# A change to a kernel

A Trainium2 kernel in raw Bass. Each change is traced through the code before it is run; then its result is given, and at the end why.

## The inputs

From the reference program:

~~~python
kernel_name = 'mk_adj_resnorm_d1_adj_r2_368dfd'
_drawn_inputs = setup_inputs
def setup_inputs(seed: int=0):
    np.random.seed(seed)
    _w = jnp.asarray
    def _rec_inputs():
        import jax
        import jax.numpy as jnp
        _gk = jax.random.key(seed)
        x = -0.0005963 + 1.001 * jax.random.normal(jax.random.fold_in(_gk, 1), (2048, 256), jnp.float32)
        _a = jax.random.bernoulli(jax.random.fold_in(_gk, 2), 0.0078125, (2048, 2048))
        _a = jnp.logical_or(_a, jnp.swapaxes(_a, -1, -2))
        _a = jnp.logical_or(_a, jnp.eye(2048, dtype=bool))
        _af = _a.astype(jnp.float32)
        adj = _af
        return (x, adj)
    x, adj = _rec_inputs()
    def _L0_gnn_setup():
        import jax, jax.numpy as jnp
        import numpy as np
        N = 3072
        D_IN = 256
        D_OUT = 256
        DENSITY = 0.005
        key = jax.random.key(seed)
        ks = jax.random.split(key, 12)
        x = jax.random.normal(ks[0], (N, D_IN), dtype=jnp.float32)
        adj_a = (jax.random.uniform(ks[1], (N, N)) < DENSITY).astype(jnp.float32)
        adj_b = (jax.random.uniform(ks[2], (N, N)) < DENSITY).astype(jnp.float32)
        W_sa = jax.random.normal(ks[3], (D_IN, D_OUT), dtype=jnp.float32) * (1.414 / np.sqrt(D_IN + D_OUT))
        a_sa = jax.random.normal(ks[4], (1, 2 * D_OUT), dtype=jnp.float32) * (1.414 / np.sqrt(1 + 2 * D_OUT))
        stdv = 1.0 / np.sqrt(D_OUT)
        W_gcnb = jax.random.uniform(ks[5], (D_IN, D_OUT), minval=-stdv, maxval=stdv, dtype=jnp.float32)
        b_gcnb = jax.random.uniform(ks[6], (D_OUT,), minval=-stdv, maxval=stdv, dtype=jnp.float32)
        s = 1.0 / np.sqrt(2 * D_IN)
        Wa = jax.random.uniform(ks[7], (1, 2 * D_IN), minval=-s, maxval=s, dtype=jnp.float32)
        ba = jax.random.uniform(ks[8], (1,), minval=-s, maxval=s, dtype=jnp.float32)
        Wb = jax.random.uniform(ks[9], (1, 2 * D_IN), minval=-s, maxval=s, dtype=jnp.float32)
        bb = jax.random.uniform(ks[10], (1,), minval=-s, maxval=s, dtype=jnp.float32)
        return {'x': x, 'adj_a': adj_a, 'adj_b': adj_b, 'W_sa': W_sa, 'a_sa': a_sa, 'W_gcnb': W_gcnb, 'b_gcnb': b_gcnb, 'Wa': Wa, 'ba': ba, 'Wb': Wb, 'bb': bb}
    _L0_gnn_all = _L0_gnn_setup()
    _L0_gnn_in = {k: v for k, v in _L0_gnn_all.items() if k in ('W_sa', 'a_sa', 'W_gcnb', 'b_gcnb', 'Wa', 'ba', 'Wb', 'bb')}
    del _L0_gnn_all
    return {'x': x, 'adj': adj, 'L0_gnn_W_sa': _L0_gnn_in['W_sa'], 'L0_gnn_a_sa': _L0_gnn_in['a_sa'], 'L0_gnn_W_gcnb': _L0_gnn_in['W_gcnb'], 'L0_gnn_b_gcnb': _L0_gnn_in['b_gcnb'], 'L0_gnn_Wa': _L0_gnn_in['Wa'], 'L0_gnn_ba': _L0_gnn_in['ba'], 'L0_gnn_Wb': _L0_gnn_in['Wb'], 'L0_gnn_bb': _L0_gnn_in['bb']}
def setup_inputs(seed=0):
    import zlib
    import numpy as np
    out = dict(_drawn_inputs(seed))
    spreads = {}
    factors = {'L0_gnn_a_sa': 5.401, 'L0_gnn_b_gcnb': 8.0, 'L0_gnn_Wa': 4.394}
    for name, (base, spread) in spreads.items():
        noise = np.random.default_rng([zlib.crc32(name.encode()), seed]).standard_normal(out[name].shape)
        drawn = base * np.exp(spread * noise) if base else spread * noise
        out[name] = jnp.asarray(drawn.astype(out[name].dtype))
    for name, factor in factors.items():
        out[name] = (out[name] * factor).astype(out[name].dtype)
    return out
~~~

## The kernel

This version passes the check below. Parts that the changes do not touch are left out, as marked.

~~~python
from contextlib import ExitStack
import math
import concourse.bass as bass
from concourse import mybir
F32 = mybir.dt.float32
F16 = mybir.dt.float16
BF16 = mybir.dt.bfloat16
ALU = mybir.AluOpType
ACT = mybir.ActivationFunctionType
AX = mybir.AxisListType
MAXABS = bass.bass_isa.ReduceOp.absmax
MAX = bass.bass_isa.ReduceOp.max
P = 128
N = 2048
D = 256
KT = D // P
JT = N // P
IB = 512
NB = N // IB
IT = IB // P
GJ = 4
NG = JT // GJ
RC = 2 * D + 4
HC = D + 1
G0 = D + 2
GC = D + 2
ST = 8
SF = 8
LEAK = 0.01
EPS_SUM = 1e-5
EPS_VAR = 1e-5
CUT = (0, 3, 7, 11, 16)
NC = len(CUT) - 1
S6_AFTER = 8
ROW_AFTER = 10
WARM = 16
LEAD = 8
TAIL = 7
GCN_BESIDE = {0: 2, 2: 3}
FSHIFT = 14 * math.log(2.0)
XTOP = 2.0 ** 14
RDOWN = 2.0 ** -21
TINY = 1e-30
UNSCALE = 1.0 / (XTOP * XTOP * RDOWN)
def graph_layer(nc, xT, xrows, adjT, w_rhs, w_small, w_saT, a_cols, b_row, gate_bias, expo, eye, out):
    with ExitStack() as ctx:
        def sb(name, shape, dt):
            return ctx.enter_context(nc.sbuf_tensor(name, shape, dt))
        def psum(name):
            return ctx.enter_context(nc.psum_tensor(name, [P, 512], F32))
        def sem(name):
            return ctx.enter_context(nc.semaphore(name))
        x_t = sb("x_t", [P, KT * N], F32)
        x_parts = sb("x_parts", [P, 2, KT * N], F16)
        x_hi, x_lo = x_parts[:, 0, :], x_parts[:, 1, :]
        warm = sb("warm", [P, IB], F16)
        w_f = sb("w_f", [P, KT, 2 * D], F32)
        w_hi = sb("w_hi", [P, KT, 2 * D], F16)
        w_lo = sb("w_lo", [P, KT, 2 * D], F16)
        w6 = sb("w6", [P, KT, 6], F32)
        wsat = sb("wsat", [P, KT, D], F32)
        acols = sb("acols", [P, KT, 2], F32)
        ident = sb("ident", [P, P], F32)
        sl_cols = sb("sl_cols", [P, JT], F32)
        sl_rows = sb("sl_rows", [JT, P], F32)
        peaks_x = sb("peaks_x", [P, NC], F32)
        peaks_w = sb("peaks_w", [P, 2], F32)
        top_x = sb("top_x", [P, NC + 1], F32)
        top_w = sb("top_w", [P, 2], F32)
        scale_x = sb("scale_x", [P, NC + 1], F32)
        r_down = sb("r_down", [P, NC], F32)
        scale_w = sb("scale_w", [P, 2], F32)
        w6_parts = sb("w6_parts", [P, KT, 12], F16)
        w6_hi, w6_lo = w6_parts[:, :, 0:6], w6_parts[:, :, 6:12]
        unscale6 = sb("unscale6", [P, NC], F32)
        unscale = sb("unscale", [P, 1], F32)
        unscale_z = sb("unscale_z", [P, 1], F32)
        rscale = sb("rscale", [P, 1], F32)
        s6_low = sb("s6_low", [P, JT, 6], F32)
        s6 = sb("s6", [P, JT, 6], F32)
# ... lines 81 to 89 left out
        zc = sb("zc", [P, JT, 2], F32)
        zbias = sb("zbias", [P, 2], F32)
        bg = sb("bg", [P, D], F32)
        halfpow = sb("halfpow", [P, IT], F32)
        u_f = sb("u_f", [P, JT, 2], F32)
        sl_wide = sb("sl_wide", [P, N], F32)
        adj = sb("adj", [P, NB * JT * IB], F16)
        f_32 = sb("f_32", [P, SF, IB], F32)
        f_hi = sb("f_hi", [P, ST, IB], F16)
        f_lo = sb("f_lo", [P, ST, IB], F16)
        r_hi = sb("r_hi", [P, JT, RC], F16)
        r_lo = sb("r_lo", [P, JT, RC], F16)
# ... lines 102 to 126 left out
        att = [psum(f"att{i}") for i in range(IT)]
        gcn = [psum(f"gcn{i}") for i in range(IT)]
        v_loaded = sem("v_loaded")
        w_loaded = sem("w_loaded")
        misc_loaded = sem("misc_loaded")
        x_loaded = [sem(f"x_loaded{c}") for c in range(NC)]
        sl_stored = sem("sl_stored")
        sl_ready = [sem(f"sl_ready{i}") for i in range(2)]
        sl_picked = sem("sl_picked")
        sl_turned = sem("sl_turned")
        sl_in_rows = sem("sl_in_rows")
        eye_loaded = sem("eye_loaded")
        warm_set = sem("warm_set")
        rows_loaded = sem("rows_loaded")
        adj_dma = [sem(f"adj_dma{i}") for i in range(4)]
        adj_ready = sem("adj_ready")
        v_done = sem("v_done")
        v_copied = sem("v_copied")
        s6_done = sem("s6_done")
        s6_copied = sem("s6_copied")
        peak_w_done = sem("peak_w_done")
        peak_6_done = sem("peak_6_done")
        peak_x_done = [sem(f"peak_x_done{c}") for c in range(NC)]
        top_w_done = sem("top_w_done")
        top_6_done = sem("top_6_done")
        top_x_done = sem("top_x_done")
        dve_step = sem("dve_step")
        scale_w_set = sem("scale_w_set")
        scale_x_set = [sem(f"scale_x_set{c}") for c in range(NC)]
        r_down_set = sem("r_down_set")
        w6_split = sem("w6_split")
# ... lines 158 to 167 left out
        rl_done = sem("rl_done")
        r_cols = sem("r_cols")
# ... lines 170 to 193 left out
        stored = sem("stored")
        sl_dram = nc.dram_tensor("sl_dram", (JT, P), F32, kind="Internal").ap()
        block = ctx.enter_context(nc.Block())
        r_banks = [*att, *gcn[2:]]
        def chunk(t):
            return sum(t >= cut for cut in CUT[1:-1])
        def cols(c):
            return slice(KT * CUT[c] * P, KT * CUT[c + 1] * P)
        def feats(k, t):
            c = chunk(t)
            first = KT * CUT[c] * P + k * (CUT[c + 1] - CUT[c]) * P + (t - CUT[c]) * P
            return slice(first, first + P)
        def down(t):
            return r_down[:, chunk(t):chunk(t) + 1]
        def r_bank(t):
            return r_banks[t % len(r_banks)][:].rearrange("p (h d) -> p h d", h=2)
        def halves(r, t):
            return r[:, t, 0:2 * G0].rearrange("p (h d) -> p h d", h=2)[:, :, 0:D]
        def wait_sums(eng, b, it):
            if it == IT - 1 and not (isinstance(b, int) and b == NB - 1):
                eng.wait_ge(unit_used, b * JT + JT)
            else:
                eng.wait_ge(sums_done, b * (IT - 1) + it + 1)
        @block.sync
        def _(sp):
            for c in range(NC):
                sp.dma_start(x_t[:, cols(c)], xT[:, cols(c)]).then_inc(x_loaded[c], 16)
            sp.dma_start(wsat[:], w_saT).then_inc(v_loaded, 16)
            sp.dma_start(acols[:], a_cols).then_inc(v_loaded, 16)
            sp.dma_start(w6[:, :, 0:4], w_small).then_inc(v_loaded, 16)
            sp.dma_start(ident[:], eye).then_inc(eye_loaded, 16)
            sp.dma_start(zbias[:], gate_bias.partition_broadcast(P)).then_inc(misc_loaded, 16)
            sp.dma_start(bg[:], b_row.partition_broadcast(P)).then_inc(misc_loaded, 16)
            sp.dma_start(halfpow[:], expo.partition_broadcast(P)).then_inc(misc_loaded, 16)
            sp.wait_ge(sl_in_rows, 1)
            sp.dma_start(sl_dram, sl_rows[:]).then_inc(sl_stored, 16)
            sp.wait_ge(sl_stored, 16)
            for half, tiles in enumerate((slice(0, IT), slice(IT, JT))):
                sp.dma_start(sl_wide[:, tiles.start * P:tiles.stop * P],
                             sl_dram[tiles, :].rearrange("t p -> (t p)").partition_broadcast(P))\
                  .then_inc(sl_ready[half], 16)
            sp.wait_ge(adj_ready, NB * NG)
            sp.dma_start(x_r[:], xrows).then_inc(rows_loaded, 16)
            with sp.Fori(0, NB - 1) as b:
                sp.wait_ge(res_out, b * IT + IT)
                sp.dma_start(out[:, bass.ds(b * IT, IT), :],
                             x_r[:, bass.ds(b * IT, IT), :]).then_inc(stored, 16)
            for m in range(JT - IT, JT):
                if m < JT - 1:
                    sp.wait_ge(res_out, m + 1)
                else:
                    sp.wait_ge(last_out, 1)
                sp.dma_start(out[:, m, :], x_r[:, m, :]).then_inc(stored, 16)
            sp.wait_ge(stored, (NB - 1 + IT) * 16)
        @block.gpsimd
        def _(pool):
            def load_adj(n):
                pool.dma_start(adj[:, n * GJ * IB:(n + 1) * GJ * IB],
                               adjT[:, n * GJ * IB:(n + 1) * GJ * IB]).then_inc(adj_dma[n % 4], 16)
            def landed(n):
                pool.wait_ge(adj_dma[n % 4], 16 * (n // 4 + 1))
                pool.sem_inc(adj_ready, 1)
            def top_of_x(c):
                pool.wait_ge(peak_x_done[c], 1)
                nc.gpsimd.partition_all_reduce(top_x[:, c:c + 1], peaks_x[:, c:c + 1], P,
                                               MAXABS).then_inc(top_x_done, 1)
            pool.wait_ge(peak_w_done, 1)
            nc.gpsimd.partition_all_reduce(top_w[:, 0:1], peaks_w[:, 0:1], P, MAXABS).then_inc(top_w_done, 1)
            top_of_x(0)
            top_of_x(1)
            load_adj(0)
            top_of_x(2)
            top_of_x(3)
            pool.wait_ge(peak_6_done, 1)
            nc.gpsimd.partition_all_reduce(top_w[:, 1:2], peaks_w[:, 1:2], P, MAXABS).then_inc(top_6_done, 1)
            load_adj(1)
            load_adj(2)
            load_adj(3)
            landed(0)
            landed(1)
            pool.wait_ge(nsr_top_done, 1)
            nc.gpsimd.partition_all_reduce(shift[:], nsr_top[:], P, MAX).then_inc(shift_done, 1)
            landed(2)
            pool.wait_ge(sl_ready[0], 16)
            for n in range(4, NB * NG):
                load_adj(n)
                landed(n - 1)
            landed(NB * NG - 1)
            pool.wait_ge(misc_loaded, 16 * 3)
            with pool.Fori(0, NB - 1) as b:
                pool.wait_ge(var_set, b + 1)
                nc.gpsimd.tensor_tensor(rstd[:], var_eps[:], halfpow[:], ALU.pow).then_inc(rstd_done, 1)
            for it in range(IT):
                pool.wait_ge(var_set, NB + it)
                nc.gpsimd.tensor_tensor(rstd[:, it:it + 1], var_eps[:, it:it + 1], halfpow[:, it:it + 1],
                                        ALU.pow).then_inc(rstd_done, 1)
        @block.scalar
        def _(act):
            def exp_f(b, jt):
                nc.scalar.activation(f_32[:, jt % SF, :], sl_wide[:, bass.ds(b * IB, IB)], ACT.Exp,
                                     bias=expo_b[:, jt:jt + 1], scale=-(1.0 - LEAK)).then_inc(exp_done, 1)
            def cast_f(p, jt):
                act.wait_ge(f32_done, 2 * p + 2)
                if not isinstance(p, int) or 2 * p >= ST:
                    act.wait_ge(unit_used, 2 * p - ST + 2)
                nc.scalar.copy(f_hi[:, jt % ST:jt % ST + 2, :], f_32[:, jt % SF:jt % SF + 2, :])\
                  .then_inc(fh_done, 1)
            def pair(p, b, jt):
                exp_f(b, jt)
                exp_f(b, jt + 1)
                if not isinstance(p, int) or p >= 1:
                    cast_f(p - 1, (jt - 2) % JT)
            def x_high(c):
                act.wait_ge(scale_x_set[c], 1)
                nc.scalar.activation(x_hi[:, cols(c)], x_t[:, cols(c)], ACT.Copy,
                                     scale=scale_x[:, c:c + 1]).then_inc(xh_done[c], 1)
            def sum_of_x(c):
                act.wait_ge(x_loaded[c], 16)
                nc.scalar.activation(x_lo[:, cols(c)], x_t[:, cols(c)], ACT.Abs,
                                     accum_out=peaks_x[:, c:c + 1]).then_inc(peak_x_done[c], 1)
            act.dma_start(w_f[:], w_rhs).then_inc(w_loaded, 16)
            sum_of_x(0)
            act.wait_ge(scale_w_set, 1)
            for k in range(KT):
                nc.scalar.activation(w_hi[:, k, :], w_f[:, k, :], ACT.Copy,
                                     scale=scale_w[:, 0:1]).then_inc(wh_done, 1)
            sum_of_x(1)
            x_high(1)
            sum_of_x(3)
            x_high(2)
            act.wait_ge(v_done, 1)
            nc.scalar.copy(w6[:, :, 4:6], gcn[0][:, 0:2 * KT].rearrange("p (k c) -> p k c", k=KT))\
              .then_inc(v_copied, 1)
            x_high(3)
            act.wait_ge(r_down_set, 1)
            for t in range(JT):
                act.wait_ge(r_done, t + 1)
                nc.scalar.activation(halves(r_hi, t), r_bank(t), ACT.Copy, scale=down(t)).then_inc(rh_done, 1)
                if t == S6_AFTER + 2:
                    act.wait_ge(expo_set, 1)
                    nc.scalar.activation(q[:], s6[:, :, 4], ACT.Exp, bias=expo_q[:], scale=-LEAK).then_inc(q_done, 1)
                    nc.scalar.activation(cap[:], expo_c[:], ACT.Exp).then_inc(cap_done, 1)
                if t == ROW_AFTER:
                    act.wait_ge(sl_turned, 1)
                    nc.scalar.copy(sl_rows[:], gcn[0][0:JT, 0:P]).then_inc(sl_in_rows, 1)
            act.wait_ge(sl_ready[0], 16)
            for p in range(JT // 2):
                pair(p, 0, 2 * p)
            def sums_copy(b):
                for it in range(IT):
                    wait_sums(act, b, it)
                    nc.scalar.copy(gcn_s[:, it, :], gcn[it][:, 0:GC]).then_inc(gcn_out, 1)
                    nc.scalar.copy(att_s[:, it, 0:HC], att[it][:, 0:HC]).then_inc(att_out, 1)
            def normalise(b):
                act.wait_ge(norm_set, b + 1)
                for it in range(IT):
                    nc.scalar.activation(x_r[:, bass.ds(b * IT + it, 1), :], res[:, it, :], ACT.Identity,
                                         scale=rstd[:, it:it + 1], bias=nmr[:, it:it + 1]).then_inc(res_out, 1)
            def tanh_gates(b):
                act.wait_ge(z_set, b + 1)
                nc.scalar.activation(th_z[:], z[:], ACT.Tanh, scale=0.5).then_inc(thz_done, 1)
            def gated_gcn(b, it, gates):
                act.wait_ge(mixa_done, b * IT + it + 1)
                act.wait_ge(gate_set, gates)
                nc.scalar.activation(mix_b[:, it, :], mix_a[:, it, :], ACT.Copy,
                                     scale=gate[:, it, 1:2]).then_inc(mixb_done, 1)
            def tanh_mix(b, it):
                act.wait_ge(mixc_done, b * IT + it + 1)
                nc.scalar.activation(th[:, it, :], mix_c[:, it, :], ACT.Tanh, scale=0.5).then_inc(th_done, 1)
            act.wait_ge(sl_ready[1], 16)
# ... lines 364 to 382 left out
            def gate_tanh(it):
                act.wait_ge(z_set, NB + it)
                nc.scalar.activation(th_z[:, it, :], z[:, it, :], ACT.Tanh, scale=0.5).then_inc(thz_done, 1)
            def tile_normalise(it):
                act.wait_ge(norm_set, NB + it)
                nc.scalar.activation(x_r[:, (NB - 1) * IT + it, :], res[:, it, :], ACT.Identity,
                                     scale=rstd[:, it:it + 1], bias=nmr[:, it:it + 1]).then_inc(res_out, 1)
# ... lines 390 to 403 left out
        def _(dve):
            chain = [0]
            def link(ins):
                chain[0] += 1
                ins.then_inc(dve_step, 1)
                dve.wait_ge(dve_step, chain[0])
# ... lines 410 to 415 left out
            def low_part(p, jt):
                dve.wait_ge(fh_done, p + 1)
                if not isinstance(p, int) or 2 * p >= ST:
                    dve.wait_ge(unit_used, 2 * p - ST + 2)
                nc.vector.tensor_tensor(f_lo[:, jt % ST:jt % ST + 2, :], f_32[:, jt % SF:jt % SF + 2, :],
                                        f_hi[:, jt % ST:jt % ST + 2, :], ALU.subtract).then_inc(fl_done, 1)
            def masks(p, b, jt):
                if jt % GJ == 0:
                    dve.wait_ge(adj_ready, b * NG + jt // GJ + 1)
                masked_f(2 * p, b, jt)
                masked_f(2 * p + 1, b, jt + 1)
            def pair(p, b, jt):
                if not isinstance(p, int) or p >= 2:
                    low_part(p - 2, (jt - 4) % JT)
                masks(p, b, jt)
            def x_low(c):
                dve.wait_ge(xh_done[c], 1)
                nc.vector.scalar_tensor_tensor(
                    out=x_lo[:, cols(c)], in0=x_t[:, cols(c)], scalar=scale_x[:, c:c + 1],
                    in1=x_hi[:, cols(c)], op0=ALU.mult, op1=ALU.subtract).then_inc(xl_done, 1)
            nc.vector.memset(warm[:], 0.0).then_inc(warm_set, 1)
            nc.vector.memset(r_hi[:, :, D:D + 2], 1.0).then_inc(r_cols, 1)
            def peak_of_x(c):
                dve.wait_ge(x_loaded[c], 16)
                nc.vector.tensor_reduce(peaks_x[:, c:c + 1], x_t[:, cols(c)], AX.X, ALU.max,
                                        apply_absolute_value=True).then_inc(peak_x_done[c], 1)
            def scale_of(scale, top):
                link(nc.vector.reciprocal(scale, top))
                return nc.vector.tensor_scalar(scale, scale, XTOP, XTOP / TINY, ALU.mult, ALU.min)
            def scale_of_x(c):
                dve.wait_ge(top_x_done, c + 1)
                scale_of(scale_x[:, c:c + 1], top_x[:, c:c + 1]).then_inc(scale_x_set[c], 1)
            def w_low(k):
                dve.wait_ge(wh_done, k + 1)
                nc.vector.scalar_tensor_tensor(out=w_lo[:, k, :], in0=w_f[:, k, :], scalar=scale_w[:, 0:1],
                                               in1=w_hi[:, k, :], op0=ALU.mult,
                                               op1=ALU.subtract).then_inc(w_split, 1)
            dve.wait_ge(w_loaded, 16)
            nc.vector.tensor_reduce(peaks_w[:, 0:1], w_f[:], AX.XY, ALU.max,
                                    apply_absolute_value=True).then_inc(peak_w_done, 1)
            scale_of_x(0)
            dve.wait_ge(scale_x_set[0], 1)
            nc.vector.tensor_scalar(x_hi[:, cols(0)], x_t[:, cols(0)], scale_x[:, 0:1], None,
                                    ALU.mult).then_inc(xh_done[0], 1)
            dve.wait_ge(top_w_done, 1)
            scale_of(scale_w[:, 0:1], top_w[:, 0:1]).then_inc(scale_w_set, 1)
            w_low(0)
            w_low(1)
            x_low(0)
            scale_of_x(1)
            peak_of_x(2)
            x_low(1)
            scale_of_x(2)
            x_low(2)
            scale_of_x(3)
            link(nc.vector.tensor_reduce(top_x[:, NC:NC + 1], top_x[:, 0:NC], AX.X, ALU.max))
            link(scale_of(scale_x[:, NC:NC + 1], top_x[:, NC:NC + 1]))
            nc.vector.tensor_scalar(r_down[:], top_x[:, 0:NC], scale_x[:, NC:NC + 1], RDOWN / XTOP, ALU.mult,
                                    ALU.mult).then_inc(r_down_set, 1)
            x_low(3)
            dve.wait_ge(v_loaded, 16 * 3)
            dve.wait_ge(v_copied, 1)
            nc.vector.tensor_reduce(peaks_w[:, 1:2], w6[:], AX.XY, ALU.max,
                                    apply_absolute_value=True).then_inc(peak_6_done, 1)
            dve.wait_ge(top_6_done, 1)
            link(scale_of(scale_w[:, 1:2], top_w[:, 1:2]))
            link(nc.vector.tensor_scalar(w6_hi, w6[:], scale_w[:, 1:2], None, ALU.mult))
            nc.vector.scalar_tensor_tensor(out=w6_lo, in0=w6[:], scalar=scale_w[:, 1:2], in1=w6_hi,
                                           op0=ALU.mult, op1=ALU.subtract).then_inc(w6_split, 1)
            nc.vector.tensor_scalar(unscale[:], top_x[:, NC:NC + 1], top_w[:, 0:1], UNSCALE, ALU.mult, ALU.mult)
            nc.vector.tensor_scalar(unscale_z[:], top_x[:, NC:NC + 1], top_w[:, 1:2], UNSCALE, ALU.mult, ALU.mult)
            nc.vector.tensor_scalar(unscale6[:], top_x[:, 0:NC], top_w[:, 1:2], 1.0 / (XTOP * XTOP), ALU.mult,
                                    ALU.mult)
            link(nc.vector.tensor_scalar(rscale[:], scale_x[:, NC:NC + 1], scale_w[:, 1:2], RDOWN, ALU.mult, ALU.mult))
            def small_columns():
                dve.wait_ge(s6_done, 1)
                products = gcn[1][:, 0:JT * 12].rearrange("p (t c) -> p t c", t=JT)
                link(nc.vector.tensor_copy(s6_low[:], products[:, :, 6:12]))
                link(nc.vector.tensor_tensor(s6[:], products[:, :, 0:6], s6_low[:], ALU.add))
                for c in range(NC):
                    tiles = slice(CUT[c], CUT[c + 1])
                    nc.vector.tensor_scalar(s6[:, tiles, :], s6[:, tiles, :], unscale6[:, c:c + 1], None,
                                            ALU.mult).then_inc(s6_copied, 1)
                dve.wait_ge(s6_copied, NC)
                nc.vector.tensor_copy(sl_cols[:], s6[:, :, 4]).then_inc(sl_picked, 1)
                link(nc.vector.tensor_scalar(nsr[:], s6[:, :, 5], -LEAK, None, ALU.mult))
                nc.vector.tensor_reduce(nsr_top[:], nsr[:], AX.X, ALU.max).then_inc(nsr_top_done, 1)
                link(nc.vector.tensor_scalar(u_f[:], s6[:, :, 0:2], rscale[:], None, ALU.mult))
                link(nc.vector.tensor_copy(r_hi[:, :, G0 + D:G0 + D + 2], u_f[:]))
                nc.vector.tensor_tensor(r_lo[:, :, G0 + D:G0 + D + 2], u_f[:], r_hi[:, :, G0 + D:G0 + D + 2],
                                        ALU.subtract).then_inc(r_cols, 1)
                dve.wait_ge(misc_loaded, 16 * 3)
                for c in range(2):
                    nc.vector.tensor_scalar(zc[:, :, c], s6[:, :, 2 + c], zbias[:, c:c + 1], None, ALU.add)
            def exponents():
                dve.wait_ge(shift_done, 1)
                nc.vector.tensor_scalar(expo_q[:], shift[:], -FSHIFT, None, ALU.add)
                nc.vector.tensor_scalar(expo_c[:], nsr[:], shift[:], FSHIFT, ALU.subtract, ALU.add)
                nc.vector.tensor_scalar(expo_b[:], s6[:, :, 5], -1.0, None, ALU.mult).then_inc(dve_step, 1)
                chain[0] += 1
                dve.wait_ge(dve_step, chain[0])
                nc.vector.tensor_scalar(expo_b[:], expo_b[:], shift[:], FSHIFT, ALU.subtract, ALU.add)\
                  .then_inc(expo_set, 1)
            for t in range(JT):
                dve.wait_ge(rh_done, t + 1)
                nc.vector.scalar_tensor_tensor(
                    out=halves(r_lo, t), in0=r_bank(t), scalar=down(t),
                    in1=halves(r_hi, t), op0=ALU.mult, op1=ALU.subtract).then_inc(rl_done, 1)
                if t == S6_AFTER:
                    small_columns()
                if t == S6_AFTER + 1:
                    exponents()
                if t == S6_AFTER + 2:
                    dve.wait_ge(cap_done, 1)
            dve.wait_ge(q_done, 1)
            nc.vector.tensor_scalar(q_un[:], q[:], unscale[:], None, ALU.mult)
            for p in range(JT // 2):
                pair(p, 0, 2 * p)
            base = chain[0]
            LINKS = 7
            def block_link(b, k, ins):
                ins.then_inc(dve_step, 1)
                dve.wait_ge(dve_step, base + b * LINKS + k + 1)
            def gates_in(b):
                dve.wait_ge(gcn_out, (b + 1) * IT + IT)
                nc.vector.scalar_tensor_tensor(out=z[:], in0=gcn_s[:, :, D:D + 2], scalar=unscale_z[:],
                                               in1=zc[:, bass.ds(b * IT, IT), :], op0=ALU.mult,
                                               op1=ALU.add).then_inc(z_set, 1)
                dve.wait_ge(att_out, (b + 1) * IT + IT)
                block_link(b, 0, nc.vector.tensor_tensor(den[:], att_s[:, :, D], q[:, bass.ds(b * IT, IT)],
# ... lines 546 to 550 left out
            def gates_out(b):
                dve.wait_ge(thz_done, b + 1)
                nc.vector.tensor_scalar(gate[:], th_z[:], 0.5, 0.5, ALU.mult, ALU.add).then_inc(gate_set, 1)
                dve.wait_ge(gate_set, b + 1)
                block_link(b, 4, nc.vector.tensor_tensor(alpha2[:], alpha[:], gate[:, :, 0], ALU.mult))
            def gcn_message(it, gcn_in):
                nc.vector.scalar_tensor_tensor(out=mix_a[:, it, :], in0=gcn_in, scalar=unscale[:], in1=bg[:],
                                               op0=ALU.mult, op1=ALU.add).then_inc(mixa_done, 1)
# ... lines 559 to 581 left out
            def norm_bias(b):
                dve.wait_ge(rstd_done, b + 1)
                nc.vector.scalar_tensor_tensor(out=nmr[:], in0=mean[:], scalar=-1.0, in1=rstd[:], op0=ALU.mult,
                                               op1=ALU.mult).then_inc(norm_set, 1)
# ... lines 586 to 609 left out
            def mark(ins):
                chain[0] += 1
                ins.then_inc(dve_step, 1)
                return chain[0]
# ... lines 614 to 618 left out
            def gcn_of(it):
                gate_input(it)
                gcn_message(it, gcn[it][:, 0:D])
            def gates_of(it):
                dve.wait_ge(thz_done, NB + it)
                nc.vector.tensor_scalar(gate[:, it, :], th_z[:, it, :], 0.5, 0.5, ALU.mult,
                                        ALU.add).then_inc(gate_set, 1)
            def tile_steps(it):
# ... lines 627 to 647 left out
                nc.vector.tensor_scalar(var_eps[:, one], mv[:, it, 1:2], EPS_VAR, None,
                                        ALU.add).then_inc(var_set, 1)
            def tile_norm_bias(it):
                one = slice(it, it + 1)
# ... lines 652 to 655 left out
            def normalise_last():
                it = IT - 1
                dve.wait_ge(rstd_done, NB + it)
                nc.vector.tensor_scalar(x_r[:, JT - 1, :], res[:, it, :], mv[:, it, 0:1], rstd[:, it:it + 1],
                                        ALU.subtract, ALU.mult).then_inc(last_out, 1)
            gcn_of(0)
            gcn_of(1)
# ... lines 663 to 667 left out
            normalise_last()
        @block.tensor
        def _(pe):
            pe.wait_ge(warm_set, 1)
            for _ in range(WARM):
                nc.tensor.matmul(gcn[0][:], warm[:, 0:P], warm[:], start=True, stop=True, skip_group_check=True)
            def small_weights():
                pe.wait_ge(v_loaded, 16 * 3)
                for k in range(KT):
                    for dk in range(KT):
                        ins = nc.tensor.matmul(gcn[0][:, 2 * k:2 * k + 2], wsat[:, dk, k * P:(k + 1) * P],
                                               acols[:, dk, :], start=(dk == 0), stop=(dk == KT - 1))
                ins.then_inc(v_done, 1)
            def x_product(t, i):
                xx, ww = ((x_hi, w_hi), (x_hi, w_lo), (x_lo, w_hi))[i]
                for k in range(KT):
                    if t == 0 and i == 0:
                        pe.wait_ge(wh_done, k + 1)
                    if t == 0 and i == 1:
                        pe.wait_ge(w_split, k + 1)
                    ins = nc.tensor.matmul(r_banks[t % len(r_banks)][:], xx[:, feats(k, t)], ww[:, k, :],
                                           start=(i == 0 and k == 0), stop=(i == 2 and k == KT - 1))
                return ins
# ... lines 691 to 699 left out
            for i in range(3):
                if i == 2:
                    pe.wait_ge(xl_done, 1)
                for t in range(CUT[1]):
                    ins = x_product(t, i)
                    if i == 2:
                        ins.then_inc(r_done, 1)
            small_weights()
            for t in range(CUT[1], JT):
                if t >= len(r_banks):
                    pe.wait_ge(rl_done, t - len(r_banks) + 1)
                if t in CUT:
                    pe.wait_ge(xh_done[chunk(t)], 1)
                x_product(t, 0)
                x_product(t, 1)
                if t in CUT:
                    pe.wait_ge(xl_done, chunk(t) + 1)
                x_product(t, 2).then_inc(r_done, 1)
                if t == S6_AFTER:
                    pe.wait_ge(w6_split, 1)
                    pe.wait_ge(xl_done, NC)
                    for m in range(JT):
                        ins = small_products(m)
                    ins.then_inc(s6_done, 1)
                if t == ROW_AFTER:
                    pe.wait_ge(eye_loaded, 16)
                    pe.wait_ge(v_copied, 1)
                    pe.wait_ge(sl_picked, 1)
                    nc.tensor.transpose(gcn[0][0:JT, 0:P], sl_cols[:], ident[:]).then_inc(sl_turned, 1)
            pe.wait_ge(r_cols, 2)
            pe.wait_ge(s6_copied, NC)
            pe.wait_ge(sl_in_rows, 1)
            pe.sem_inc(gcn_out, IT)
            pe.sem_inc(att_out, IT)
# ... lines 734 to 742 left out
            def high_part(b, jt, it):
                f = f_hi[:, jt % ST, it * P:(it + 1) * P]
                if jt == 0:
                    pe.wait_ge(rl_done, JT - IT + it + 1)
                    pe.wait_ge(att_out, b * IT + it + 1)
                nc.tensor.matmul(att[it][:, 0:HC], f, r_hi[:, jt, 0:HC], start=(jt == 0), stop=False,
                                 skip_group_check=True)
                nc.tensor.matmul(att[it][:, 0:D], f, r_lo[:, jt, 0:D], start=False, stop=False,
                                 skip_group_check=True)
            def low_part(b, jt, it):
# ... lines 753 to 755 left out
                if jt == JT - 1 and (it < IT - 1 or b is last):
                    ins.then_inc(sums_done, 1)
                return ins
            def unit(b, jt):
                pe.wait_ge(rl_done, max(jt + 1, JT - IT))
                if jt % GJ == 0:
                    pe.wait_ge(adj_ready, b * NG + jt // GJ + 1)
# ... lines 763 to 807 left out
            def tail_adj(it):
                for jt in range(JT - TAIL, JT):
                    ins = adj_part(last, jt, it)
                ins.then_inc(gcn_sums, 1)
# ... lines 812 to 824 left out
def kernel(x, adj, L0_gnn_W_sa, L0_gnn_a_sa, L0_gnn_W_gcnb, L0_gnn_b_gcnb, L0_gnn_Wa, L0_gnn_ba, L0_gnn_Wb,
# ... lines 826 to 832 left out
    def rows(m):
        return np.ascontiguousarray(m.reshape(-1, P, m.shape[-1]).transpose(1, 0, 2))
# ... lines 835 to 850 left out
    args = [nc.dram_tensor(name, a.shape, mybir.dt.from_np(a.dtype), kind="ExternalInput").ap()
            for name, a in arrays.items()]
    out = nc.dram_tensor("out_dram", (P, JT, D), F32, kind="ExternalOutput").ap()
# ... lines 854 to 858 left out
~~~

## The check

Each version is built for the chip and then run in the instruction-level simulator with its race detector on. The run must end, and the outputs must be finite and agree with the reference within bounds. A version can fail by a data race, a semaphore race, a deadlock, NaN or inf, wrong values, a read of memory that it has not written, or a refusal by the build. The simulator fills memory that was never written with NaN and refuses most reads of bytes that still belong to an earlier tile. The race detector takes semaphore waits and drains, with what follows from them, as order. Queue order serves between TensorE's matmuls and transposes, except in the row-tile case below; on another engine it does not order a compute instruction's write after an earlier compute instruction's read, whatever the distance. It also counts as data races, when nothing orders them, two engines on one PSUM bank and 32-partition quadrant, reads included; two matmuls from different row tiles of one tiling mode into one bank and quadrant; and two Pool instructions in which different Q7 cores both read or both write the same 16 partitions, the cores being counted from each operand's start partition. A wait on an engine's compute instruction covers its earlier compute instructions. Most reads of SBUF or PSUM bytes last written under another tensor's name are refused, padding included.

## Change 1, to the kernel above

~~~diff
--- before.py
+++ after.py
@@ -10,6 +10,7 @@
 AX = mybir.AxisListType
 MAXABS = bass.bass_isa.ReduceOp.absmax
 MAX = bass.bass_isa.ReduceOp.max
+ADD = bass.bass_isa.ReduceOp.add
 P = 128
 N = 2048
 D = 256
@@ -31,15 +32,19 @@
 EPS_VAR = 1e-5
 CUT = (0, 3, 7, 11, 16)
 NC = len(CUT) - 1
-S6_AFTER = 8
-ROW_AFTER = 10
-WARM = 16
+SMALL_AFTER = 5
+S6_AFTER = 7
+COLS_AFTER = 6
+EXPO_AFTER = 8
+ROW_AFTER = 11
+WARM = 12
+BRIDGE = 5
 LEAD = 8
 TAIL = 7
 GCN_BESIDE = {0: 2, 2: 3}
 FSHIFT = 14 * math.log(2.0)
 XTOP = 2.0 ** 14
-RDOWN = 2.0 ** -21
+RDOWN = 2.0 ** -14
 TINY = 1e-30
 UNSCALE = 1.0 / (XTOP * XTOP * RDOWN)
 def graph_layer(nc, xT, xrows, adjT, w_rhs, w_small, w_saT, a_cols, b_row, gate_bias, expo, eye, out):
@@ -54,6 +59,7 @@
         x_parts = sb("x_parts", [P, 2, KT * N], F16)
         x_hi, x_lo = x_parts[:, 0, :], x_parts[:, 1, :]
         warm = sb("warm", [P, IB], F16)
+        ones = sb("ones", [P, P], F32)
         w_f = sb("w_f", [P, KT, 2 * D], F32)
         w_hi = sb("w_hi", [P, KT, 2 * D], F16)
         w_lo = sb("w_lo", [P, KT, 2 * D], F16)
@@ -64,7 +70,7 @@
         sl_cols = sb("sl_cols", [P, JT], F32)
         sl_rows = sb("sl_rows", [JT, P], F32)
         peaks_x = sb("peaks_x", [P, NC], F32)
-        peaks_w = sb("peaks_w", [P, 2], F32)
+        peaks_w = sb("peaks_w", [P, KT + 1], F32)
         top_x = sb("top_x", [P, NC + 1], F32)
         top_w = sb("top_w", [P, 2], F32)
         scale_x = sb("scale_x", [P, NC + 1], F32)
@@ -91,7 +97,6 @@
         zbias = sb("zbias", [P, 2], F32)
         bg = sb("bg", [P, D], F32)
         halfpow = sb("halfpow", [P, IT], F32)
-        u_f = sb("u_f", [P, JT, 2], F32)
         sl_wide = sb("sl_wide", [P, N], F32)
         adj = sb("adj", [P, NB * JT * IB], F16)
         f_32 = sb("f_32", [P, SF, IB], F32)
@@ -127,7 +132,7 @@
         att = [psum(f"att{i}") for i in range(IT)]
         gcn = [psum(f"gcn{i}") for i in range(IT)]
         v_loaded = sem("v_loaded")
-        w_loaded = sem("w_loaded")
+        w_loaded = [sem(f"w_loaded{k}") for k in range(KT)]
         misc_loaded = sem("misc_loaded")
         x_loaded = [sem(f"x_loaded{c}") for c in range(NC)]
         sl_stored = sem("sl_stored")
@@ -137,6 +142,10 @@
         sl_in_rows = sem("sl_in_rows")
         eye_loaded = sem("eye_loaded")
         warm_set = sem("warm_set")
+        ones_set = sem("ones_set")
+        r_low_cols = sem("r_low_cols")
+        rscale_set = sem("rscale_set")
+        sums_kept = sem("sums_kept")
         rows_loaded = sem("rows_loaded")
         adj_dma = [sem(f"adj_dma{i}") for i in range(4)]
         adj_ready = sem("adj_ready")
@@ -149,7 +158,7 @@
         peak_x_done = [sem(f"peak_x_done{c}") for c in range(NC)]
         top_w_done = sem("top_w_done")
         top_6_done = sem("top_6_done")
-        top_x_done = sem("top_x_done")
+        top_x_done = [sem(f"top_x_done{c}") for c in range(NC)]
         dve_step = sem("dve_step")
         scale_w_set = sem("scale_w_set")
         scale_x_set = [sem(f"scale_x_set{c}") for c in range(NC)]
@@ -194,7 +203,10 @@
         stored = sem("stored")
         sl_dram = nc.dram_tensor("sl_dram", (JT, P), F32, kind="Internal").ap()
         block = ctx.enter_context(nc.Block())
-        r_banks = [*att, *gcn[2:]]
+        r_banks = [att[0], att[1], gcn[0], gcn[2], gcn[3], att[2], att[3]]
+        sum_x, sum_w = gcn[2][:, 0:1], gcn[3][:, 0:1]
+        v_cols = gcn[1][:, 0:2 * KT]
+        sl_turn = gcn[1][0:JT, 0:P]
         def chunk(t):
             return sum(t >= cut for cut in CUT[1:-1])
         def cols(c):
@@ -256,17 +268,14 @@
             def top_of_x(c):
                 pool.wait_ge(peak_x_done[c], 1)
                 nc.gpsimd.partition_all_reduce(top_x[:, c:c + 1], peaks_x[:, c:c + 1], P,
-                                               MAXABS).then_inc(top_x_done, 1)
-            pool.wait_ge(peak_w_done, 1)
-            nc.gpsimd.partition_all_reduce(top_w[:, 0:1], peaks_w[:, 0:1], P, MAXABS).then_inc(top_w_done, 1)
-            top_of_x(0)
+                                               MAXABS).then_inc(top_x_done[c], 1)
             top_of_x(1)
             load_adj(0)
             top_of_x(2)
             top_of_x(3)
+            load_adj(1)
             pool.wait_ge(peak_6_done, 1)
-            nc.gpsimd.partition_all_reduce(top_w[:, 1:2], peaks_w[:, 1:2], P, MAXABS).then_inc(top_6_done, 1)
-            load_adj(1)
+            nc.gpsimd.partition_all_reduce(top_w[:, 1:2], peaks_w[:, KT:KT + 1], P, ADD).then_inc(top_6_done, 1)
             load_adj(2)
             load_adj(3)
             landed(0)
@@ -311,8 +320,8 @@
                 act.wait_ge(x_loaded[c], 16)
                 nc.scalar.activation(x_lo[:, cols(c)], x_t[:, cols(c)], ACT.Abs,
                                      accum_out=peaks_x[:, c:c + 1]).then_inc(peak_x_done[c], 1)
-            act.dma_start(w_f[:], w_rhs).then_inc(w_loaded, 16)
-            sum_of_x(0)
+            for k in range(KT):
+                act.dma_start(w_f[:, k, :], w_rhs[:, k, :]).then_inc(w_loaded[k], 16)
             act.wait_ge(scale_w_set, 1)
             for k in range(KT):
                 nc.scalar.activation(w_hi[:, k, :], w_f[:, k, :], ACT.Copy,
@@ -321,21 +330,26 @@
             x_high(1)
             sum_of_x(3)
             x_high(2)
-            act.wait_ge(v_done, 1)
-            nc.scalar.copy(w6[:, :, 4:6], gcn[0][:, 0:2 * KT].rearrange("p (k c) -> p k c", k=KT))\
-              .then_inc(v_copied, 1)
-            x_high(3)
             act.wait_ge(r_down_set, 1)
             for t in range(JT):
                 act.wait_ge(r_done, t + 1)
                 nc.scalar.activation(halves(r_hi, t), r_bank(t), ACT.Copy, scale=down(t)).then_inc(rh_done, 1)
-                if t == S6_AFTER + 2:
+                if t == 1:
+                    x_high(3)
+                    act.wait_ge(v_done, 1)
+                    nc.scalar.copy(w6[:, :, 4:6], v_cols.rearrange("p (k c) -> p k c", k=KT)).then_inc(v_copied, 1)
+                if t == COLS_AFTER + 1:
+                    act.wait_ge(rscale_set, 1)
+                    act.wait_ge(s6_copied, NC)
+                    nc.scalar.activation(r_hi[:, :, G0 + D:G0 + D + 2], s6[:, :, 0:2], ACT.Copy,
+                                         scale=rscale[:]).then_inc(r_cols, 1)
+                if t == EXPO_AFTER + 1:
                     act.wait_ge(expo_set, 1)
                     nc.scalar.activation(q[:], s6[:, :, 4], ACT.Exp, bias=expo_q[:], scale=-LEAK).then_inc(q_done, 1)
                     nc.scalar.activation(cap[:], expo_c[:], ACT.Exp).then_inc(cap_done, 1)
                 if t == ROW_AFTER:
                     act.wait_ge(sl_turned, 1)
-                    nc.scalar.copy(sl_rows[:], gcn[0][0:JT, 0:P]).then_inc(sl_in_rows, 1)
+                    nc.scalar.copy(sl_rows[:], sl_turn).then_inc(sl_in_rows, 1)
             act.wait_ge(sl_ready[0], 16)
             for p in range(JT // 2):
                 pair(p, 0, 2 * p)
@@ -433,6 +447,7 @@
                 nc.vector.scalar_tensor_tensor(
                     out=x_lo[:, cols(c)], in0=x_t[:, cols(c)], scalar=scale_x[:, c:c + 1],
                     in1=x_hi[:, cols(c)], op0=ALU.mult, op1=ALU.subtract).then_inc(xl_done, 1)
+            nc.vector.memset(ones[:], 1.0).then_inc(ones_set, 1)
             nc.vector.memset(warm[:], 0.0).then_inc(warm_set, 1)
             nc.vector.memset(r_hi[:, :, D:D + 2], 1.0).then_inc(r_cols, 1)
             def peak_of_x(c):
@@ -443,50 +458,57 @@
                 link(nc.vector.reciprocal(scale, top))
                 return nc.vector.tensor_scalar(scale, scale, XTOP, XTOP / TINY, ALU.mult, ALU.min)
             def scale_of_x(c):
-                dve.wait_ge(top_x_done, c + 1)
-                scale_of(scale_x[:, c:c + 1], top_x[:, c:c + 1]).then_inc(scale_x_set[c], 1)
+                dve.wait_ge(top_x_done[c], 1)
+                scale_of(scale_x[:, c:c + 1], top_x[:, c:c + 1] if c else sum_x).then_inc(scale_x_set[c], 1)
+            def peak_of_w(k):
+                dve.wait_ge(w_loaded[k], 16)
+                nc.vector.tensor_reduce(peaks_w[:, k:k + 1], w_f[:, k, :], AX.X, ALU.max,
+                                        apply_absolute_value=True).then_inc(peak_w_done, 1)
             def w_low(k):
                 dve.wait_ge(wh_done, k + 1)
                 nc.vector.scalar_tensor_tensor(out=w_lo[:, k, :], in0=w_f[:, k, :], scalar=scale_w[:, 0:1],
                                                in1=w_hi[:, k, :], op0=ALU.mult,
                                                op1=ALU.subtract).then_inc(w_split, 1)
-            dve.wait_ge(w_loaded, 16)
-            nc.vector.tensor_reduce(peaks_w[:, 0:1], w_f[:], AX.XY, ALU.max,
-                                    apply_absolute_value=True).then_inc(peak_w_done, 1)
+            peak_of_w(0)
+            peak_of_x(0)
+            peak_of_w(1)
             scale_of_x(0)
+            dve.wait_ge(top_w_done, 1)
+            scale_of(scale_w[:, 0:1], sum_w).then_inc(scale_w_set, 1)
             dve.wait_ge(scale_x_set[0], 1)
             nc.vector.tensor_scalar(x_hi[:, cols(0)], x_t[:, cols(0)], scale_x[:, 0:1], None,
                                     ALU.mult).then_inc(xh_done[0], 1)
-            dve.wait_ge(top_w_done, 1)
-            scale_of(scale_w[:, 0:1], top_w[:, 0:1]).then_inc(scale_w_set, 1)
             w_low(0)
             w_low(1)
             x_low(0)
             scale_of_x(1)
             peak_of_x(2)
+            nc.vector.tensor_copy(top_x[:, 0:1], sum_x)
+            nc.vector.tensor_copy(top_w[:, 0:1], sum_w).then_inc(sums_kept, 1)
+            dve.wait_ge(sums_kept, 1)
             x_low(1)
             scale_of_x(2)
-            x_low(2)
             scale_of_x(3)
             link(nc.vector.tensor_reduce(top_x[:, NC:NC + 1], top_x[:, 0:NC], AX.X, ALU.max))
             link(scale_of(scale_x[:, NC:NC + 1], top_x[:, NC:NC + 1]))
             nc.vector.tensor_scalar(r_down[:], top_x[:, 0:NC], scale_x[:, NC:NC + 1], RDOWN / XTOP, ALU.mult,
                                     ALU.mult).then_inc(r_down_set, 1)
-            x_low(3)
-            dve.wait_ge(v_loaded, 16 * 3)
-            dve.wait_ge(v_copied, 1)
-            nc.vector.tensor_reduce(peaks_w[:, 1:2], w6[:], AX.XY, ALU.max,
-                                    apply_absolute_value=True).then_inc(peak_6_done, 1)
-            dve.wait_ge(top_6_done, 1)
-            link(scale_of(scale_w[:, 1:2], top_w[:, 1:2]))
-            link(nc.vector.tensor_scalar(w6_hi, w6[:], scale_w[:, 1:2], None, ALU.mult))
-            nc.vector.scalar_tensor_tensor(out=w6_lo, in0=w6[:], scalar=scale_w[:, 1:2], in1=w6_hi,
-                                           op0=ALU.mult, op1=ALU.subtract).then_inc(w6_split, 1)
-            nc.vector.tensor_scalar(unscale[:], top_x[:, NC:NC + 1], top_w[:, 0:1], UNSCALE, ALU.mult, ALU.mult)
-            nc.vector.tensor_scalar(unscale_z[:], top_x[:, NC:NC + 1], top_w[:, 1:2], UNSCALE, ALU.mult, ALU.mult)
-            nc.vector.tensor_scalar(unscale6[:], top_x[:, 0:NC], top_w[:, 1:2], 1.0 / (XTOP * XTOP), ALU.mult,
-                                    ALU.mult)
-            link(nc.vector.tensor_scalar(rscale[:], scale_x[:, NC:NC + 1], scale_w[:, 1:2], RDOWN, ALU.mult, ALU.mult))
+            x_low(2)
+            def small_peak():
+                dve.wait_ge(v_loaded, 16 * 3)
+                dve.wait_ge(v_copied, 1)
+                nc.vector.tensor_reduce(peaks_w[:, KT:KT + 1], w6[:], AX.XY, ALU.max,
+                                        apply_absolute_value=True).then_inc(peak_6_done, 1)
+            def small_split():
+                dve.wait_ge(top_6_done, 1)
+                link(scale_of(scale_w[:, 1:2], top_w[:, 1:2]))
+                link(nc.vector.tensor_scalar(w6_hi, w6[:], scale_w[:, 1:2], None, ALU.mult))
+                nc.vector.scalar_tensor_tensor(out=w6_lo, in0=w6[:], scalar=scale_w[:, 1:2], in1=w6_hi,
+                                               op0=ALU.mult, op1=ALU.subtract).then_inc(w6_split, 1)
+                nc.vector.tensor_scalar(rscale[:], scale_x[:, NC:NC + 1], scale_w[:, 1:2], RDOWN, ALU.mult,
+                                        ALU.mult).then_inc(rscale_set, 1)
+                link(nc.vector.tensor_scalar(unscale6[:], top_x[:, 0:NC], top_w[:, 1:2], 1.0 / (XTOP * XTOP),
+                                             ALU.mult, ALU.mult))
             def small_columns():
                 dve.wait_ge(s6_done, 1)
                 products = gcn[1][:, 0:JT * 12].rearrange("p (t c) -> p t c", t=JT)
@@ -500,13 +522,11 @@
                 nc.vector.tensor_copy(sl_cols[:], s6[:, :, 4]).then_inc(sl_picked, 1)
                 link(nc.vector.tensor_scalar(nsr[:], s6[:, :, 5], -LEAK, None, ALU.mult))
                 nc.vector.tensor_reduce(nsr_top[:], nsr[:], AX.X, ALU.max).then_inc(nsr_top_done, 1)
-                link(nc.vector.tensor_scalar(u_f[:], s6[:, :, 0:2], rscale[:], None, ALU.mult))
-                link(nc.vector.tensor_copy(r_hi[:, :, G0 + D:G0 + D + 2], u_f[:]))
-                nc.vector.tensor_tensor(r_lo[:, :, G0 + D:G0 + D + 2], u_f[:], r_hi[:, :, G0 + D:G0 + D + 2],
-                                        ALU.subtract).then_inc(r_cols, 1)
-                dve.wait_ge(misc_loaded, 16 * 3)
-                for c in range(2):
-                    nc.vector.tensor_scalar(zc[:, :, c], s6[:, :, 2 + c], zbias[:, c:c + 1], None, ALU.add)
+            def low_columns():
+                dve.wait_ge(r_cols, 2)
+                nc.vector.scalar_tensor_tensor(out=r_lo[:, :, G0 + D:G0 + D + 2], in0=s6[:, :, 0:2], scalar=rscale[:],
+                                               in1=r_hi[:, :, G0 + D:G0 + D + 2], op0=ALU.mult,
+                                               op1=ALU.subtract).then_inc(r_low_cols, 1)
             def exponents():
                 dve.wait_ge(shift_done, 1)
                 nc.vector.tensor_scalar(expo_q[:], shift[:], -FSHIFT, None, ALU.add)
@@ -521,16 +541,28 @@
                 nc.vector.scalar_tensor_tensor(
                     out=halves(r_lo, t), in0=r_bank(t), scalar=down(t),
                     in1=halves(r_hi, t), op0=ALU.mult, op1=ALU.subtract).then_inc(rl_done, 1)
-                if t == S6_AFTER:
+                if t == 1:
+                    x_low(3)
+                if t == 2:
+                    small_peak()
+                if t == 3:
+                    small_split()
+                if t == COLS_AFTER:
                     small_columns()
-                if t == S6_AFTER + 1:
+                if t == EXPO_AFTER:
                     exponents()
-                if t == S6_AFTER + 2:
+                if t == EXPO_AFTER + 1:
+                    low_columns()
                     dve.wait_ge(cap_done, 1)
+            for p in range(JT // 2):
+                pair(p, 0, 2 * p)
+            nc.vector.tensor_scalar(unscale_z[:], top_x[:, NC:NC + 1], top_w[:, 1:2], UNSCALE, ALU.mult, ALU.mult)
+            link(nc.vector.tensor_scalar(unscale[:], top_x[:, NC:NC + 1], top_w[:, 0:1], UNSCALE, ALU.mult, ALU.mult))
             dve.wait_ge(q_done, 1)
             nc.vector.tensor_scalar(q_un[:], q[:], unscale[:], None, ALU.mult)
-            for p in range(JT // 2):
-                pair(p, 0, 2 * p)
+            dve.wait_ge(misc_loaded, 16 * 3)
+            for c in range(2):
+                nc.vector.tensor_scalar(zc[:, :, c], s6[:, :, 2 + c], zbias[:, c:c + 1], None, ALU.add)
             base = chain[0]
             LINKS = 7
             def block_link(b, k, ins):
@@ -668,15 +700,28 @@
             normalise_last()
         @block.tensor
         def _(pe):
+            def zeros(count):
+                for _ in range(count):
+                    nc.tensor.matmul(gcn[0][:], warm[:, 0:P], warm[:], start=True, stop=True, skip_group_check=True)
             pe.wait_ge(warm_set, 1)
-            for _ in range(WARM):
-                nc.tensor.matmul(gcn[0][:], warm[:, 0:P], warm[:], start=True, stop=True, skip_group_check=True)
+            zeros(WARM)
+            pe.wait_ge(ones_set, 1)
+            pe.wait_ge(peak_x_done[0], 1)
+            nc.tensor.matmul(sum_x, ones[:], peaks_x[:, 0:1], start=True, stop=True,
+                             skip_group_check=True).then_inc(top_x_done[0], 1)
+            for k in range(KT):
+                pe.wait_ge(peak_w_done, k + 1)
+                ins = nc.tensor.matmul(sum_w, ones[:], peaks_w[:, k:k + 1], start=(k == 0), stop=(k == KT - 1),
+                                       skip_group_check=True)
+            ins.then_inc(top_w_done, 1)
+            zeros(BRIDGE)
             def small_weights():
                 pe.wait_ge(v_loaded, 16 * 3)
                 for k in range(KT):
                     for dk in range(KT):
-                        ins = nc.tensor.matmul(gcn[0][:, 2 * k:2 * k + 2], wsat[:, dk, k * P:(k + 1) * P],
-                                               acols[:, dk, :], start=(dk == 0), stop=(dk == KT - 1))
+                        ins = nc.tensor.matmul(v_cols[:, 2 * k:2 * k + 2], wsat[:, dk, k * P:(k + 1) * P],
+                                               acols[:, dk, :], start=(dk == 0), stop=(dk == KT - 1),
+                                               skip_group_check=True)
                 ins.then_inc(v_done, 1)
             def x_product(t, i):
                 xx, ww = ((x_hi, w_hi), (x_hi, w_lo), (x_lo, w_hi))[i]
@@ -704,18 +749,22 @@
                     ins = x_product(t, i)
                     if i == 2:
                         ins.then_inc(r_done, 1)
-            small_weights()
             for t in range(CUT[1], JT):
                 if t >= len(r_banks):
                     pe.wait_ge(rl_done, t - len(r_banks) + 1)
                 if t in CUT:
                     pe.wait_ge(xh_done[chunk(t)], 1)
+                if t == CUT[1]:
+                    pe.wait_ge(sums_kept, 1)
                 x_product(t, 0)
                 x_product(t, 1)
                 if t in CUT:
                     pe.wait_ge(xl_done, chunk(t) + 1)
                 x_product(t, 2).then_inc(r_done, 1)
+                if t == SMALL_AFTER:
+                    small_weights()
                 if t == S6_AFTER:
+                    pe.wait_ge(v_copied, 1)
                     pe.wait_ge(w6_split, 1)
                     pe.wait_ge(xl_done, NC)
                     for m in range(JT):
@@ -723,10 +772,10 @@
                     ins.then_inc(s6_done, 1)
                 if t == ROW_AFTER:
                     pe.wait_ge(eye_loaded, 16)
-                    pe.wait_ge(v_copied, 1)
                     pe.wait_ge(sl_picked, 1)
-                    nc.tensor.transpose(gcn[0][0:JT, 0:P], sl_cols[:], ident[:]).then_inc(sl_turned, 1)
+                    nc.tensor.transpose(sl_turn, sl_cols[:], ident[:]).then_inc(sl_turned, 1)
             pe.wait_ge(r_cols, 2)
+            pe.wait_ge(r_low_cols, 1)
             pe.wait_ge(s6_copied, NC)
             pe.wait_ge(sl_in_rows, 1)
             pe.sem_inc(gcn_out, IT)
@@ -743,7 +792,7 @@
             def high_part(b, jt, it):
                 f = f_hi[:, jt % ST, it * P:(it + 1) * P]
                 if jt == 0:
-                    pe.wait_ge(rl_done, JT - IT + it + 1)
+                    pe.wait_ge(rl_done, JT)
                     pe.wait_ge(att_out, b * IT + it + 1)
                 nc.tensor.matmul(att[it][:, 0:HC], f, r_hi[:, jt, 0:HC], start=(jt == 0), stop=False,
                                  skip_group_check=True)
~~~

### Trace

1. The hunks, in order.
- Constants: `ADD`; `SMALL_AFTER`, `COLS_AFTER`, `EXPO_AFTER`, `BRIDGE`; `S6_AFTER` 8 to 7, `ROW_AFTER` 10 to 11, `WARM` 12, `RDOWN` 2^-21 to 2^-14.
- SBUF: `ones` added, `peaks_w` three columns wide, `u_f` gone.
- Semaphores: `w_loaded` and `top_x_done` become lists; `ones_set`, `r_low_cols`, `rscale_set`, `sums_kept` are new.
- PSUM: seven `r_banks`; `sum_x` in gcn2, `sum_w` in gcn3, `v_cols` and `sl_turn` in gcn1.
- Pool: the reductions of W and of x chunk 0 go; the w6 reduction uses ADD.
- Scalar: split W load, `sum_of_x(0)` removed, `x_high(3)` and the v copy moved into the t loop, u columns written here.
- Vector: `peak_of_w`, `peak_of_x(0)`, small work spread over t, `unscale`, `q_un` and `zc` moved after the pairs.
- Tensor: ones-matmuls, bridge, moved small products, `rl_done` wait of JT.

2. Opening handshake. Vector runs `peak_of_w(0)`, `peak_of_x(0)`, `peak_of_w(1)`, then `dve.wait_ge(top_x_done[0], 1)`. Tensor waits `warm_set`, `ones_set`, `peak_x_done[0]`, writes `sum_x`, then waits `peak_w_done` 1 and 2 and increments `top_w_done` on the second matmul. All three peaks precede Vector's first wait on Tensor, so no cycle forms. `ones` and each peak column are written before they are read. Both matmul operands are fp32 and the outputs are PSUM.

3. Are gcn2 and gcn3 overwritten or collided with while Vector reads the sums? Vector reads them in `scale_of` and in the two copies ending in `.then_inc(sums_kept, 1)`. Meanwhile Tensor writes gcn3 while Vector reads gcn2, then bridge zeros to gcn0, then t = 0, 1, 2 to att0, att1, gcn0. At t = 3 (gcn2), `if t == CUT[1]: pe.wait_ge(sums_kept, 1)` stands before the product. t = 4 (gcn3) follows it. Closed by that wait.

4. Scalar's start. `w_hi` reads `w_f` with no direct wait on `w_loaded`. Scalar waits `scale_w_set`, which Vector sets after both `w_loaded[k]` waits, so the order follows. `sum_of_x(1)` leaves scratch in `x_lo`; `x_low(1)` comes after `scale_of_x(1)`, which waits on Pool, which waits on `peak_x_done[1]`. Chunk 0 now has no scratch write at all.

5. Chunk chain. Scalar: w_hi, sum 1, x_high 1, sum 3, x_high 2, `r_down_set`. Vector: scale 1, peak 2, copies, x_low 1, scale 2, scale 3, r_down, x_low 2. `scale_of_x(3)` needs sum 3, which follows `x_high(1)`, which needs only `scale_x_set[1]`. `x_low(2)` needs `x_high(2)`, which needs `scale_x_set[2]`, already set. The `xl_done` order stays 0, 1, 2, 3, as `pe.wait_ge(xl_done, chunk(t) + 1)` requires. The maximum over `top_x` reads column 0 after `sums_kept` and the rest after `top_x_done[c]`.

6. Does the t loop deadlock? Scalar after t = 1 does `x_high(3)` and waits `v_done`. Tensor reaches `small_weights` after t = 5. Tiles 3 to 5 need `xh_done[1]`, `sums_kept` and `xl_done` 2, all set before the Vector loop, and t < 7 needs no `rl_done`. So `v_done` arrives. Vector t = 1 does `x_low(3)` after Scalar's `x_high(3)`; t = 2 needs `v_copied`; t = 3 needs Pool's ADD, which waits only on `peak_6_done` after finished work. Tensor t = 7 needs `rl_done` 1, then `v_copied`, `w6_split` and `xl_done` 4, all set by Vector t = 3.

7. Vector at t = 6 enters `small_columns` and waits `s6_done`, produced after Tensor's t = 7. Is that a cycle? Tensor t = 7 needs nothing beyond Vector t = 3, so it is not. Scalar at t = 7 waits `rscale_set` and `s6_copied`, both reached at Vector t = 6 or earlier. Vector t = 8 waits `shift_done`, from Pool after `nsr_top_done`; the DMA waits in between are independent. Scalar t = 9 waits `expo_set`; Vector t = 8 needed only `rh_done` 9. Vector t = 9 waits `r_cols` 2 (Scalar t = 7) and `cap_done` (Scalar t = 9, after its `rh_done`).

8. gcn1 sharing. The v products are read by Scalar before `v_copied`, which Tensor awaits before the small products. Vector's reads of those end before `sl_picked`, awaited before the transpose. Scalar's copy of that ends at `sl_in_rows`, awaited after the loop. The Trainium skill's PSUM page treats two engines on one bank and quadrant as a collision; every handover here has its wait. The start flags in `small_products` are left out.

9. Bank reuse into the main loop. With seven banks, last use is t = 9, 10, 11 for gcn0, gcn2, gcn3, and 12 to 15 for att2, att3, att0, att1. `pe.wait_ge(rl_done, JT)` covers all att banks, and the floor of `JT - IT` = 12 in the wait of the `LEAD` loop covers the gcn banks. `adj_part` is left out.

10. u columns. `r_cols` is now incremented by two engines. Every wait on it asks for 2, the full total, so no wait can be met by a different mix. `rscale` on Vector is covered for `low_columns` by the link on the following `unscale6`. Tensor waits `r_low_cols`.

11. Numbers. Sums replace maxima for W, w6 and x chunk 0; each bounds its maximum. `ones` gives every partition the same sum, so scale and unscale agree. The per-partition W maxima sum over 256 rows to about 49 against about 0.28 before, a factor near 2^7, which `RDOWN` restores: r of about 5·2^14/(1080·49) = 1.5, fit for fp16 parts. w6 sums to about 58 and its scaled u stays near one. `UNSCALE` is derived from `RDOWN`, so finite and consistent values follow.

12. Late Vector writes: are `q_un` and both `zc` writes, unlinked, ordered before `gates_in`? `pair` lags: after p = 7 only `low_part` up to 5 has run, so parts 6 and 7 of block 0 come after `zc` in Vector order. `gates_in` waits `gcn_out`, whose Scalar copy waits `sums_done`, incremented by Tensor's low part at jt = 15. That matmul reads `f_lo` from part 7, and a wait on a Vector instruction covers its earlier ones. Its exact wait line is left out, but the data dependence sits there. `unscale` is linked, which also covers `unscale_z` before it, and `q_done` is awaited before `q_un`.

13. Space grows by 512 + 4 − 128 = 388 bytes per partition; the total cannot be formed from the printed lines. PSUM stays at eight banks.

14. Weighing: no fault was followed to a failure. The riskiest new access is the reuse of gcn2 and gcn3 for sums, closed by `pe.wait_ge(sums_kept, 1)`; the next is the unlinked `zc`, closed through `gcn_out`. The forecast is that the version passes, with residual risk in unprinted lines.

Verdict before the run: it passes the check (chance of passing: 84 in 100).

### Result

The version passed the check.

## Why change 1 passed

A near version failed with a data race:

~~~text
PsumBankConflict: PSUM bank conflict (core 0): DVE READ(gcn1) and the earlier PE WRITE(gcn1) both use PSUM bank 5, partitions 0-31, and nothing orders them: the earlier instruction is PE instruction #14 and engine DVE is only synchronized with PE instructions through #13.
Prior Instruction I-1440 :  PE Matmult wait:S[peak_w_done]>=1 out=[dt.float32@gcn1_set+257:[[512, 128], [1, 1]]] in=[dt.float32@peaks_w_set:[[3, 128], [1, 1]], dt.float32@ones_set:[[128, 128], [1, 128]]] start_tensor_calc=True stop_tensor_calc=False tile_size=(128, 128) tile_position=(0, 0) 
[cut]
~~~

From that version to this one:

~~~diff
--- before.py
+++ after.py
@@ -146,4 +146,5 @@
         r_low_cols = sem("r_low_cols")
         rscale_set = sem("rscale_set")
+        sums_kept = sem("sums_kept")
         rows_loaded = sem("rows_loaded")
         adj_dma = [sem(f"adj_dma{i}") for i in range(4)]
@@ -204,7 +205,7 @@
         block = ctx.enter_context(nc.Block())
         r_banks = [att[0], att[1], gcn[0], gcn[2], gcn[3], att[2], att[3]]
-        sum_x, sum_w = gcn[1][:, 256:257], gcn[1][:, 257:258]
-        v_cols = gcn[1][:, 260:260 + 2 * KT]
-        sl_turn = gcn[1][0:JT, 384:384 + P]
+        sum_x, sum_w = gcn[2][:, 0:1], gcn[3][:, 0:1]
+        v_cols = gcn[1][:, 0:2 * KT]
+        sl_turn = gcn[1][0:JT, 0:P]
         def chunk(t):
             return sum(t >= cut for cut in CUT[1:-1])
@@ -484,5 +485,6 @@
             peak_of_x(2)
             nc.vector.tensor_copy(top_x[:, 0:1], sum_x)
-            link(nc.vector.tensor_copy(top_w[:, 0:1], sum_w))
+            nc.vector.tensor_copy(top_w[:, 0:1], sum_w).then_inc(sums_kept, 1)
+            dve.wait_ge(sums_kept, 1)
             x_low(1)
             scale_of_x(2)
@@ -753,4 +755,6 @@
                 if t in CUT:
                     pe.wait_ge(xh_done[chunk(t)], 1)
+                if t == CUT[1]:
+                    pe.wait_ge(sums_kept, 1)
                 x_product(t, 0)
                 x_product(t, 1)
@@ -761,4 +765,5 @@
                     small_weights()
                 if t == S6_AFTER:
+                    pe.wait_ge(v_copied, 1)
                     pe.wait_ge(w6_split, 1)
                     pe.wait_ge(xl_done, NC)
@@ -768,5 +773,4 @@
                 if t == ROW_AFTER:
                     pe.wait_ge(eye_loaded, 16)
-                    pe.wait_ge(v_copied, 1)
                     pe.wait_ge(sl_picked, 1)
                     nc.tensor.transpose(sl_turn, sl_cols[:], ident[:]).then_inc(sl_turned, 1)
~~~

The place most likely to break is the pair of ones-matmuls, because Vector reads `sum_x` while Tensor is still free to write `sum_w`. Vector's wait on `top_x_done[0]` covers Tensor only through the first sum.

In the near version both sums sat in `gcn[1]`, at columns 256 and 257. The message names a write at `gcn1_set+257` with a wait on `peak_w_done`, which is the first `sum_w` matmul, PE instruction #14. Twelve `zeros(WARM)` matmuls and the `sum_x` matmul make 13, and Vector was synchronized "only ... through #13". The Vector read is likely the reciprocal on `sum_x` in `scale_of_x(0)`.

The deciding rule is in the message, and the Trainium skill's PSUM page agrees: two engines on one bank and quadrant collide even at different columns.

Here `sum_x, sum_w = gcn[2][:, 0:1], gcn[3][:, 0:1]` puts them in two banks. Those banks are also in `r_banks`, first used by t = 3 and t = 4. Vector's copies end in `.then_inc(sums_kept, 1)`, and Tensor's `if t == CUT[1]: pe.wait_ge(sums_kept, 1)` holds the product at t = 3, so both reads come first. A simulator pass settles nothing about the chip; a chip run is not run.

The trace in hindsight. The forecast was right. Step 3 decided it: "Tensor writes gcn3 while Vector reads gcn2" is the bank separation that the near version lacked, and `sums_kept` closes the later reuse at t = 3 and t = 4. Step 14 named that reuse as the riskiest access, while the near run failed on the sharing of one bank. Steps 9 and 12 leaned on `adj_part`, the low part's wait and other left-out lines, and step 8 left the flags in `small_products` open; the pass settles these for the simulator only. The magnitudes in step 11, such as the 58 for w6, were estimates; the pass supports only that values stay in bounds.

To carry over. When a reduction moves to matmuls whose results another engine reads at once, check that a result being read shares no bank and quadrant with a later, unawaited matmul, and that any borrowed bank is handed back by a wait before its next product.
